# A change to a kernel

A Trainium2 kernel in raw Bass. Each change is traced through the code before it is run; then its result is given, and at the end why.

## The inputs

From the reference program:

~~~python
kernel_name = 'mk_gnn_ffn_d1_gnn_r64_4619fe'
_drawn_inputs = setup_inputs
def setup_inputs(seed: int=0):
    np.random.seed(seed)
    _w = jnp.asarray
    def _rec_inputs():
        import jax
        import jax.numpy as jnp
        _gk = jax.random.key(seed)
        x = -6.415e-05 + 1 * jax.random.normal(jax.random.fold_in(_gk, 1), (10000, 1024), jnp.float32)
        _s = jax.random.randint(jax.random.fold_in(_gk, 2), (1250,), 0, 10000, jnp.int32)
        _d = jax.random.randint(jax.random.fold_in(_gk, 3), (1250,), 0, 10000, jnp.int32)
        _loop = jnp.arange(10000, dtype=jnp.int32)
        src = jnp.concatenate([_s, _d, _loop])
        dst = jnp.concatenate([_d, _s, _loop])
        _o = jnp.argsort(dst, stable=True)
        src = src[_o]
        dst = dst[_o]
        return (x, src, dst)
    x, src, dst = _rec_inputs()
    def _L0_gnn_setup():
        import jax, jax.numpy as jnp
        import numpy as np
        N_NODES = 10000
        N_EDGES = 2500
        DIM = 1024
        key = jax.random.key(seed)
        k1, k2, k3 = jax.random.split(key, 3)
        x = jax.random.normal(k1, (N_NODES, DIM), dtype=jnp.float32)
        edge_index = jax.random.randint(k2, (2, N_EDGES), 0, N_NODES, dtype=jnp.int64)
        W = jax.random.normal(k3, (DIM, DIM), dtype=jnp.float32) * (1.0 / np.sqrt(DIM))
        b = jnp.zeros((DIM,), dtype=jnp.float32)
        return {'x': x, 'edge_index': edge_index, 'W': W, 'b': b}
    _L0_gnn_all = _L0_gnn_setup()
    _L0_gnn_in = {k: v for k, v in _L0_gnn_all.items() if k in ('W', 'b')}
    del _L0_gnn_all
    def _L0_ffn_setup():
        import jax, jax.numpy as jnp
        import numpy as np
        D_MODEL, D_FF, RANK = (1024, 64, 256)
        B, S = (4, 64)
        key = jax.random.key(seed)
        ks = jax.random.split(key, 7)
        return {'x': jax.random.normal(ks[0], (B, S, D_MODEL), dtype=jnp.float32), 'U1': jax.random.normal(ks[1], (D_MODEL, RANK), dtype=jnp.float32) * 0.02, 'V1': jax.random.normal(ks[2], (RANK, D_FF), dtype=jnp.float32) * 0.02, 'b1': jnp.zeros((D_FF,), dtype=jnp.float32), 'U2': jax.random.normal(ks[3], (D_FF, RANK), dtype=jnp.float32) * 0.02, 'V2': jax.random.normal(ks[4], (RANK, D_MODEL), dtype=jnp.float32) * 0.02, 'b2': jnp.zeros((D_MODEL,), dtype=jnp.float32)}
    _L0_ffn_all = _L0_ffn_setup()
    _L0_ffn_in = {k: v for k, v in _L0_ffn_all.items() if k in ('U1', 'V1', 'b1', 'U2', 'V2', 'b2')}
    del _L0_ffn_all
    return {'x': x, 'src': src, 'dst': dst, 'L0_gnn_W': _L0_gnn_in['W'], 'L0_gnn_b': _L0_gnn_in['b'], 'L0_ffn_U1': _L0_ffn_in['U1'], 'L0_ffn_V1': _L0_ffn_in['V1'], 'L0_ffn_b1': _L0_ffn_in['b1'], 'L0_ffn_U2': _L0_ffn_in['U2'], 'L0_ffn_V2': _L0_ffn_in['V2'], 'L0_ffn_b2': _L0_ffn_in['b2']}
def setup_inputs(seed=0):
    import zlib
    import numpy as np
    out = dict(_drawn_inputs(seed))
    spreads = {'L0_gnn_b': (0.0, 0.1), 'L0_ffn_b1': (0.0, 0.8), 'L0_ffn_b2': (0.0, 2.0)}
    factors = {'L0_ffn_U1': 8.0, 'L0_ffn_V1': 8.0, 'L0_ffn_U2': 8.0, 'L0_ffn_V2': 8.0}
    for name, (base, spread) in spreads.items():
        noise = np.random.default_rng([zlib.crc32(name.encode()), seed]).standard_normal(out[name].shape)
        drawn = base * np.exp(spread * noise) if base else spread * noise
        out[name] = jnp.asarray(drawn.astype(out[name].dtype))
    for name, factor in factors.items():
        out[name] = (out[name] * factor).astype(out[name].dtype)
    return out
~~~

## The kernel

This version passes the check below. Parts that the changes do not touch are left out, as marked.

~~~python
from contextlib import ExitStack
import concourse.bass as bass
from concourse import mybir
def gcn_ffn(nc, x, src, dst, W, b, U1, V1, b1, U2, V2, b2, out):
    F32, F32R, F16, I32 = mybir.dt.float32, mybir.dt.float32r, mybir.dt.float16, mybir.dt.int32
    ALU = mybir.AluOpType
    ACT = mybir.ActivationFunctionType
    AX = mybir.AxisListType
    P = 128
    N, D = x.shape
    E = src.shape[0]
    RANK, FF = V1.shape
    EPS = 1e-5
    NT = (N + P - 1) // P
    LAST = N - (NT - 1) * P
    EP = max(p for p in range(1, P + 1) if E % p == 0)
    EC = E // EP
    KC = D // P
    RC = RANK // P
    H2 = D // 2
    SLOTS = P // 2
    WB = 4
    B = 4
    YB = 2
    BIG = 1000.0
    ROOT = -256.0 / 3.0
    LINKS = 9
    GROUP = 5
    assert EC % (2 * GROUP) == 0 and EC >= 4 * GROUP and GROUP * NT <= H2 and N <= 7 * 2048 and D == 1024 and FF <= 64 and H2 == 512
    ctx = ExitStack()
    with ctx:
        def sb(name, shape, dt):
            return ctx.enter_context(nc.sbuf_tensor(name, shape, dt))
        def sem(name):
            return ctx.enter_context(nc.semaphore(name))
        w_hi = sb("w_hi", [P, KC, D], F32R)
        w_lo = sb("w_lo", [P, KC, D], F32R)
        yt_hi = sb("yt_hi", [P, YB, D], F32R)
        yt_lo = sb("yt_lo", [P, YB, D], F32R)
        in_tile = sb("in_tile", [P, NT * EC], F16)
        gn_hi_t = in_tile[:, 0:2 * D].bitcast(F32R)
        in_tile3 = in_tile[:, :].rearrange("p (t c) -> p t c", c=EC)
        shared = sb("shared", [P, 19 * D], F32)
        g_t = shared[:, 0:4 * D].rearrange("p (b d) -> p b d", b=B)
        x_t = shared[:, 4 * D:8 * D].rearrange("p (b d) -> p b d", b=B)
# ... lines 46 to 55 left out
        not_first = shared[:, 0:4 * D].bitcast(F16)[0:EP, 0:NT * EC]
        count = shared[:, 4 * D:8 * D].bitcast(F16)[0:EP, 0:NT * EC]
        count3 = count.rearrange("p (t c) -> p t c", c=EC)
        u1T = shared[:, 4 * D:6 * D].rearrange("p (r n) -> p r n", r=RC)
        v2_t = shared[:, 6 * D:8 * D].rearrange("p (r n) -> p r n", r=RC)
        w_stage = shared[:, 8 * D:12 * D].rearrange("p (k n) -> p k n", k=WB)
        hots = shared[:, 8 * D:12 * D].bitcast(F16)
        node_hot = hots[:, 0:2 * GROUP * P].rearrange("p (b g n) -> p b g n", b=2, g=GROUP)
        loop_hot = hots[:, 2 * D:2 * D + 2 * GROUP * NT].rearrange("p (b g n) -> p b g n", b=2, g=GROUP)
        slot_hot = hots[:, 4 * D:4 * D + 2 * GROUP * SLOTS].rearrange("p (b g n) -> p b g n", b=2, g=GROUP)
        slot_val = hots[:, 5 * D:5 * D + 4 * GROUP * SLOTS].rearrange("p (b g v n) -> p b g v n", b=2, g=GROUP, v=2)
        u1_t = shared[:, 12 * D:14 * D].rearrange("p (k r) -> p k r", k=KC)
        u2_t = shared[:, 14 * D:14 * D + RANK]
        v1_t = shared[:, 14 * D + 256:14 * D + 256 + RC * FF].rearrange("p (r f) -> p r f", r=RC)
        u2T = shared[:, 14 * D + 512:14 * D + 512 + RC * 2 * FF].rearrange("p (r c f) -> p r c f", r=RC, c=2)
        b2_t = shared[:, 15 * D:16 * D]
        edge = [shared[:, 16 * D + i * EC:16 * D + (i + 1) * EC] for i in range(11)]
        tile_i, low_i, shi_e, dst_i, top_i, digit_i = (a.bitcast(I32) for a in edge[0:6])
        tile_f, loop_f, tile_lp, digit1, digit2 = edge[6:11]
        assert NT * EC <= 8 * D and 11 * EC <= 2 * D and KC * RANK <= 2 * D and RC * D <= 2 * D
        assert RC * FF <= 256 and RANK <= 256 and 4 * GROUP * SLOTS <= 2 * D and 2 * GROUP * P <= 2 * D and FF == 64
        gn_r = sb("gn_r", [P, D], F32R)
        uv1 = sb("uv1", [P, KC, 2, FF], F32)
        uv2_a = sb("uv2_a", [P, D], F32R)
        uv2_b = sb("uv2_b", [P, D], F32R)
# ... lines 81 to 84 left out
        tq = sb("tq", [P, NT], F32)
        ident = sb("ident", [P, P], F32)
        below = sb("below", [P, P], F16)
        iota_t = sb("iota_t", [P, NT], F32)
        iota_t16 = sb("iota_t16", [P, NT], F16)
        iota_self = sb("iota_self", [P, NT], F16)
        iota_1 = sb("iota_1", [P, P], F32)
        iota_16 = sb("iota_16", [P, P], F16)
        src_i = sb("src_i", [P, EC + 1], I32)
        didx_e = sb("didx_e", [P, EC + 1], I32)
        low1 = sb("low1", [P, EC], F32)
        tile_nb = sb("tile_nb", [P, EC], F32)
        rank1 = sb("rank1", [P, EC], F32)
# ... lines 98 to 114 left out
        most = sb("most", [P, 1], F32)
        most_row = sb("most_row", [1, 1], F32)
# ... lines 117 to 129 left out
        g_dinv = sb("g_dinv", [P, B], F32)
# ... lines 131 to 143 left out
        ps_a = ctx.enter_context(nc.psum_tensor("ps_a", [P, D], F32))
        ps_z = ctx.enter_context(nc.psum_tensor("ps_z", [P, D], F32))
        ps_t = ctx.enter_context(nc.psum_tensor("ps_t", [P, D], F32))
        ps_q = ctx.enter_context(nc.psum_tensor("ps_q", [P, D], F32))
        dinv_dram = nc.dram_tensor("dinv_dram", [P * NT, 1], F32, kind="Internal").ap()
        src_in, dst_in, u_in, b_in = sem("src_in"), sem("dst_in"), sem("u_in"), sem("b_in")
        w_in = [sem(f"w_in{k}") for k in range(KC)]
        consts = sem("consts")
        prep = sem("prep")
        tiles_ready = sem("tiles_ready")
        mask_ready = sem("mask_ready")
        ident_ready = sem("ident_ready")
        u1T_ps, u1T_sb, u2T_ps, u2T_sb = sem("u1T_ps"), sem("u1T_sb"), sem("u2T_ps"), sem("u2T_sb")
        uv1_ps, uv2_ps, uv_ready = sem("uv1_ps"), sem("uv2_ps"), sem("uv_ready")
        w_hi_ready, w_lo_ready = sem("w_hi_ready"), sem("w_lo_ready")
        count_in, base_ready = sem("count_in"), sem("base_ready")
        scanned, digits_ready = sem("scanned"), sem("digits_ready")
        b2_in, uv2_part, slot_val_ready = sem("b2_in"), sem("uv2_part"), sem("slot_val_ready")
        tq_ready, digits_ps = sem("tq_ready"), sem("digits_ps")
        hot_ready, hot_used = sem("hot_ready"), sem("hot_used")
        slot_ready, slot_used = sem("slot_ready"), sem("slot_used")
        most_ready, most_ps = sem("most_ready"), sem("most_ps")
        over_ready = sem("over_ready")
        tables_ready = sem("tables_ready")
        dinv_out = sem("dinv_out")
        g_zero = sem("g_zero")
# ... lines 170 to 182 left out
        o_idx, o_in, o_din, o_chain, o_ready, o_used = (sem(n) for n in ("o_idx", "o_in", "o_din", "o_chain", "o_ready", "o_used"))
        block = ctx.enter_context(nc.Block())
        def tile(m, j, shift):
            j += shift
            return m + j // B, j % B
        def number(m, j):
            return m * B + j
        def steps(eng, step):
            first, last = 2, (NT - 5) // B
            for i in range(-2, B * first):
                step(i // B, i % B)
            with eng.Fori(first, last) as m:
                for j in range(B):
                    step(m, j)
            for i in range(B * last, NT + 2):
                step(i // B, i % B)
        def exists(m, j):
            return not isinstance(m, int) or 0 <= number(m, j) < NT
        def wait(eng, s, value):
            if not isinstance(value, int) or value > 0:
                eng.wait_ge(s, value)
        @block.sync
        def _(sp):
# ... lines 206 to 209 left out
            sp.dma_start(v1_t, V1.rearrange("(r p) f -> p r f", p=P)).then_inc(u_in, 16)
            sp.dma_start(v2_t, V2.rearrange("(r p) n -> p r n", p=P)).then_inc(u_in, 16)
            for half in range(2):
                sp.dma_start(b1_t[half * FF:(half + 1) * FF, :], b1.rearrange("(f o) -> f o", o=1)).then_inc(b_in, 16)
            for row in (64, 96):
                sp.dma_start(b2_t[row:row + 1, :], b2.rearrange("(o n) -> o n", o=1)).then_inc(b2_in, 16)
            for k in range(KC):
                if k >= WB:
                    sp.wait_ge(w_lo_ready, k - WB + 1)
                sp.dma_start(w_stage[:, k % WB, :], W[k * P:(k + 1) * P, :]).then_inc(w_in[k], 16)
            def load(m, j):
                rows = LAST if isinstance(m, int) and number(m, j) == NT - 1 else P
                wait(sp, x1_ready, number(m, j) - B + 1)
                sp.dma_start(x_t[0:rows, j, :], x[bass.ds(number(m, j) * P, rows), :]).then_inc(x_in[j], 16)
            sp.wait_ge(most_ready, 1)
            for t in range(B):
                load(0, t)
# ... lines 227 to 243 left out
        def _(pool):
# ... lines 245 to 257 left out
            pool.memset(h_b[:, :].bitcast(F32), 1.0).then_inc(h_one, 1)
            pool.memset(uv2_b[:, :].bitcast(F32), 0.0).then_inc(h_one, 1)
            for k in range(KC):
                pool.wait_ge(w_hi_ready, k + 1)
                pool.tensor_tensor(w_lo[:, k, :], w_stage[:, k % WB, :], w_hi[:, k, :].bitcast(F32),
                                   ALU.subtract).then_inc(w_lo_ready, 1)
            pool.memset(g_dinv[:, :], 0.0).then_inc(g_zero, 1)
            pool.wait_ge(scanned, 1)
            pool.memset(shared[:, 0:B * D], 0.0).then_inc(g_zero, 1)
            def slot_values(q):
                for r in range(2):
                    g = q * 2 + r
                    wait(pool, slot_used, g - 1)
                    pool.wait_ge(slot_ready, g + 1)
                    for v, digit in enumerate((digit1, digit2)):
                        pool.tensor_tensor(slot_val[0:EP, r, :, v, :], slot_hot[0:EP, r],
                                           digit[0:EP, bass.ds(g * GROUP, GROUP), None].to_broadcast([EP, GROUP, SLOTS]),
                                           ALU.mult).then_inc(slot_val_ready, 1)
            slot_values(0)
            with pool.Fori(1, EC // (2 * GROUP)) as q:
                slot_values(q)
            pool.wait_ge(tables_ready, 1)
            pool.memset(in_tile[:, 0:2 * D].bitcast(F32), 0.0).then_inc(g_zero, 1)
            last_row = pool.to_reg(N - 1)
            last_dinv = pool.to_reg(P * NT - 1)
# ... lines 283 to 318 left out
            def general(m, j):
                t = number(m, j)
                with pool.Fori(0, EC // 2) as q:
                    for r in range(2):
                        n = t * EC + q * 2 + r
                        pool.wait_ge(o_idx, n * 2 + 2)
                        pool.wait_ge(o_ready, n + 1)
                        stage_edges(q * 2 + r + 1, 1 - r)
                        pool.indirect_dma_start(
                            out=og_t[0:EP, :], out_offset=None, in_=x,
                            in_offset=bass.IndirectOffsetOnAxis(ap=o_src[0:EP, r:r + 1], axis=0),
                            bounds_check=last_row, oob_is_err=False).then_inc(o_in, 16)
                        pool.indirect_dma_start(
                            out=o_dinv[0:EP, :], out_offset=None, in_=dinv_dram,
                            in_offset=bass.IndirectOffsetOnAxis(ap=o_didx[0:EP, r:r + 1], axis=0),
                            bounds_check=last_dinv, oob_is_err=False).then_inc(o_din, 16)
# ... lines 335 to 362 left out
                main(False)
        @block.scalar
        def _(act):
            act.wait_ge(u1T_ps, 1)
            act.copy(u1T[:, 0, :], ps_t[:, :]).then_inc(u1T_sb, 1)
            act.copy(u1T[:, 1, :], ps_q[:, :]).then_inc(u1T_sb, 1)
            act.wait_ge(u2T_ps, 1)
            for c in range(2):
                act.copy(u2T[:, :, c, :], ps_z[:, 0:RC * FF].rearrange("p (r f) -> p r f", r=RC)).then_inc(u2T_sb, 1)
            for k in range(KC):
                act.wait_ge(w_in[k], 16)
                act.copy(w_hi[:, k, :], w_stage[:, k % WB, :]).then_inc(w_hi_ready, 1)
            act.wait_ge(uv1_ps, 1)
            for c in range(2):
                act.copy(uv1[:, :, c, :], ps_t[:, 0:KC * FF].rearrange("p (k f) -> p k f", k=KC)).then_inc(uv_ready, 1)
            act.wait_ge(uv2_ps, 1)
            act.copy(uv2_a[:, :], ps_q[:, :]).then_inc(uv_ready, 1)
            act.wait_ge(b2_in, 32)
            act.wait_ge(h_one, 2)
            for row in (64, 96):
                act.copy(uv2_b[row:row + 1, :], b2_t[row:row + 1, :]).then_inc(uv_ready, 1)
            def high_rows(m, j):
                t = number(m, j)
                act.wait_ge(gn_ready, t + 1)
                wait(act, gn_lo, t)
                act.copy(gn_hi_t[SLOTS:P, :], gn_t[SLOTS:P, :]).then_inc(gn_hi, 1)
            def own_rows(m, j):
                t = number(m, j)
# ... lines 391 to 436 left out
        def _(dve):
            n = 0
            def chain(ins):
                nonlocal n
                n += 1
                ins.then_inc(prep, 1)
                dve.wait_ge(prep, n)
# ... lines 444 to 473 left out
            dve.tensor_scalar(digit1[e, :], digit_i[e, :], 0.0, None, ALU.add)
            dve.scalar_tensor_tensor(digit2[e, :], top_i[e, :], 256.0, low1[e, :], ALU.mult,
                                     ALU.add).then_inc(digits_ready, 1)
            dve.scalar_tensor_tensor(tile_lp[e, :], loop_f[e, :], BIG, tile_f[e, :], ALU.mult,
                                     ALU.add)
            chain(dve.scalar_tensor_tensor(tile_nb[e, :], loop_f[e, :], -BIG, tile_f[e, :], ALU.mult, ALU.add))
            dve.tensor_copy(didx_e[e, EC:EC + 1], didx_e[e, 0:1])
            dve.wait_ge(consts, 5)
            dve.tensor_tensor(in_tile3[e], iota_t[e, :, None].to_broadcast([EP, NT, EC]),
                              tile_nb[e, None, :].to_broadcast([EP, NT, EC]), ALU.is_equal).then_inc(tiles_ready, 1)
            dve.wait_ge(tiles_ready, 1)
            dve.wait_ge(uv2_ps, 1)
            dve.tensor_copy(count, in_tile[e, :]).then_inc(count_in, 1)
            dve.wait_ge(base_ready, 1)
            chain(dve.tensor_reduce(base_t[:, :], ps_a[:, 0:NT * GROUP].rearrange("p (t g) -> p t g", g=GROUP), AX.X, ALU.add))
            dve.tensor_scalar(base_t[:, :], base_t[:, :], 1024.0, None, ALU.min).then_inc(count_in, 1)
            dve.wait_ge(count_in, 2)
            chain(dve.tensor_tensor(count3[:, :, 0:1], count3[:, :, 0:1], base_t[e, :, None], ALU.add))
            dve.wait_ge(mask_ready, 2)
            dve.tensor_tensor_scan(count, not_first, count, 0.0, ALU.mult, ALU.add).then_inc(scanned, 1)
            dve.wait_ge(scanned, 1)
            chain(dve.tensor_tensor(count, count, in_tile[e, :], ALU.mult))
            left = NT
            while left > 1:
                low, left = left // 2, (left + 1) // 2
                chain(dve.tensor_tensor(count[:, 0:low * EC], count[:, 0:low * EC],
                                        count[:, left * EC:(left + low) * EC], ALU.add))
            dve.memset(most[:, :], 0.0)
            chain(dve.tensor_copy(rank1[e, :], count[:, 0:EC]))
            dve.tensor_reduce(most[e, :], rank1[e, :], AX.X, ALU.max).then_inc(most_ready, 1)
            dve.wait_ge(uv_ready, 5)
            dve.tensor_tensor(uv2_b[0:FF, :], ps_q[0:FF, :], uv2_a[0:FF, :].bitcast(F32),
                              ALU.subtract).then_inc(uv2_part, 1)
            dve.tensor_tensor(uv2_b[96:97, :], b2_t[96:97, :], uv2_b[96:97, :].bitcast(F32),
                              ALU.subtract).then_inc(uv2_part, 1)
            dve.wait_ge(w_lo_ready, KC)
            def slot_rows(q):
                for r in range(2):
                    g = q * 2 + r
                    wait(dve, slot_val_ready, g * 2 - 2)
                    dve.tensor_tensor(slot_hot[e, r], iota_16[e, None, 0:SLOTS].to_broadcast([EP, GROUP, SLOTS]),
                                      rank1[e, bass.ds(g * GROUP, GROUP), None].to_broadcast([EP, GROUP, SLOTS]),
                                      ALU.is_equal).then_inc(slot_ready, 1)
            def hot_rows(q):
                for r in range(2):
                    g = q * 2 + r
                    wait(dve, hot_used, g - 1)
                    for rows, iota, value in ((node_hot, iota_16, low1), (loop_hot, iota_self, tile_lp)):
                        width = iota.shape[1]
                        dve.tensor_tensor(rows[e, r], iota[e, None, :].to_broadcast([EP, GROUP, width]),
                                          value[e, bass.ds(g * GROUP, GROUP), None].to_broadcast([EP, GROUP, width]),
                                          ALU.is_equal).then_inc(hot_ready, 1)
            slot_rows(0)
            hot_rows(0)
            with dve.Fori(1, EC // (2 * GROUP)) as q:
                slot_rows(q)
                hot_rows(q)
            dve.wait_ge(hot_used, EC // GROUP)
            chain(dve.tensor_scalar(loops1[:, :], ps_z[:, H2:H2 + NT], 1.0, None, ALU.add))
            chain(dve.tensor_tensor(deg[:, :], loops1[:, :], ps_z[:, 0:NT], ALU.add))
            inverse_root(deg[:, :], dinv_a[:, :], dinv_y[:, :], chain)
# ... lines 535 to 537 left out
            dve.scalar_tensor_tensor(own_bi[:, :], dinv2[:, :], -1.0 / ROOT, loops1[:, :], ALU.mult,
                                     ALU.mult).then_inc(prep, 1)
            n += 1
            dve.wait_ge(slot_used, EC // GROUP)
            dve.tensor_copy(tq[:, :], ps_a[:, H2:H2 + NT]).then_inc(tq_ready, 1)
            dve.wait_ge(digits_ps, 1)
            first, second = ps_t[:, 0:NT], ps_t[:, H2:H2 + NT]
            dve.tensor_scalar(empty[:, :], second, 0.0, float(1 << 20), ALU.is_equal, ALU.mult)
# ... lines 546 to 552 left out
            chain(dve.tensor_scalar(nb_lo[:, :], nb_from[:, :], P - 1, None, ALU.bitwise_and))
            dve.scalar_tensor_tensor(nb_didx[:, :], nb_lo[:, :], float(NT), nb_hi[:, :], ALU.mult,
                                     ALU.add).then_inc(tables_ready, 1)
            dve.wait_ge(tables_ready, 1)
            dve.wait_ge(most_ps, 1)
            chain(dve.tensor_reduce(most_row[:, :], ps_q[0:1, 0:P], AX.X, ALU.max))
            dve.tensor_scalar(over_i[:, :], most_row[:, :], float(SLOTS), None, ALU.is_gt).then_inc(over_ready, 1)
            dve.wait_ge(b_in, 48)
            def links(s, start):
                done = [0]
                def link(ins):
                    done[0] += 1
                    ins.then_inc(s, 1)
                    dve.wait_ge(s, start + done[0])
                return link
# ... lines 568 to 614 left out
            def hidden_low(m, j):
                t = number(m, j)
                dve.wait_ge(h_hi, t + 1)
                dve.tensor_tensor(h_a[FF:P, :], h_t[FF:P, :], h_a[FF:P, :].bitcast(F32),
                                  ALU.subtract).then_inc(h_ready, 1)
# ... lines 620 to 665 left out
            def main(over):
                def step(m, j):
                    tm, tj = tile(m, j, 1)
                    if exists(tm, tj):
                        if over:
                            general(tm, tj)
                        mix(tm, tj, over)
                    tm, tj = tile(m, j, -2)
                    if exists(tm, tj):
                        hidden_low(tm, tj)
                    if exists(*tile(m, j, -1)) or exists(*tile(m, j, 2)):
                        coefs(m, j)
                    for shift, what in ((2, neighbour_rows), (1, low_part), (-2, result), (0, add_bias)):
                        tm, tj = tile(m, j, shift)
                        if exists(tm, tj):
                            what(tm, tj)
                if over:
                    dve.sem_inc(o_ready, 1)
                steps(dve, step)
# ... lines 685 to 691 left out
        def _(pe):
# ... lines 693 to 718 left out
            def turns(turn):
                turn(0)
                with pe.Fori(1, EC // (2 * GROUP) - 1) as q:
                    turn(q)
                turn(EC // (2 * GROUP) - 1)
            def is_at(c, value):
                return isinstance(c, int) and c == value
            def degrees(q):
                for r in range(2):
                    g = q * 2 + r
                    pe.wait_ge(hot_ready, g * 2 + 2)
                    for k in range(GROUP):
                        c = g * GROUP + k
                        pe.matmul(ps_z[:, 0:NT], node_hot[0:EP, r, k, :], in_tile3[0:EP, :, bass.ds(c, 1)],
                                  start=is_at(c, 0), stop=is_at(c, EC - 1))
                        mm = pe.matmul(ps_z[:, H2:H2 + NT], node_hot[0:EP, r, k, :], loop_hot[0:EP, r, k, :],
                                       start=is_at(c, 0), stop=is_at(c, EC - 1))
                    mm.then_inc(hot_used, 1)
            def slots(q):
                for r in range(2):
                    g = q * 2 + r
                    pe.wait_ge(slot_val_ready, g * 2 + 2)
                    for k in range(GROUP):
                        c = g * GROUP + k
                        mm = pe.matmul(ps_a[:, H2:H2 + NT], slot_val[0:EP, r, k], in_tile3[0:EP, :, bass.ds(c, 1)],
                                       start=is_at(c, 0), stop=is_at(c, EC - 1))
                    mm.then_inc(slot_used, 1)
            def both(q):
                degrees(q)
                slots(q)
            turns(both)
            pe.wait_ge(tq_ready, 1)
            pe.wait_ge(uv_ready, 3)
            for bank, digit in enumerate((ident[:, 0:SLOTS], ident[:, SLOTS:P])):
                for half in range(2):
                    mm = pe.matmul(ps_t[half * SLOTS:(half + 1) * SLOTS, bank * H2:bank * H2 + NT], digit, tq[:, :],
                                   start=True, stop=True)
            mm.then_inc(digits_ps, 1)
            pe.wait_ge(most_ready, 1)
            pe.wait_ge(uv2_part, 2)
            pe.transpose(ps_q[0:1, 0:P], most[:, :], ident[:, :]).then_inc(most_ps, 1)
            pe.wait_ge(w_hi_ready, KC)
            pe.wait_ge(w_lo_ready, KC)
            def neighbours(m, j):
                t = number(m, j)
                pe.wait_ge(gn_lo, t + 1)
                pe.wait_ge(spread_ready, t + 1)
                wait(pe, y_ready, t)
                for h in range(2):
                    mm = pe.matmul(ps_a[:, h * H2:(h + 1) * H2], spread[:, j, :], gn_r[:, h * H2:(h + 1) * H2],
                                   start=True, stop=True)
                mm.then_inc(nb_sum, 1)
            def general(m, j):
                t = number(m, j)
                with pe.Fori(0, EC) as c:
                    pe.wait_ge(o_ready, t * EC + c + 2)
                    for h in range(2):
                        mm = pe.matmul(ps_a[:, h * H2:(h + 1) * H2], o_hot[0:EP, :], on_t[0:EP, h * H2:(h + 1) * H2],
                                       start=False, stop=True, skip_group_check=True)
                    mm.then_inc(o_used, 1)
            def product(m, j, part):
                t = number(m, j)
                if part == 0:
                    pe.wait_ge(yT_lo, t + 1)
                    wait(pe, z_biased, t * 2)
                chunks, halves = range(part * KC // 4, (part + 1) * KC // 4), range(2)
                for k, h in ([(k, h) for k in chunks for h in halves] if part < 3 else
                             [(k, h) for h in halves for k in chunks]):
                    lhs_hi, lhs_lo = yt_hi[:, j % YB, k * P:(k + 1) * P], yt_lo[:, j % YB, k * P:(k + 1) * P]
                    for a, w in ((lhs_hi, w_hi), (lhs_hi, w_lo), (lhs_lo, w_hi)):
                        mm = pe.matmul(ps_z[:, h * H2:(h + 1) * H2], a, w[:, k, h * H2:(h + 1) * H2],
                                       start=(k == 0 and a is lhs_hi and w is w_hi),
                                       stop=(k == KC - 1 and a is lhs_lo))
                    if k == KC - 1:
                        mm.then_inc(z_ps, 1)
            def turn_y(m, j):
                t = number(m, j)
                pe.wait_ge(y_ready, t + 1)
                wait(pe, h_gelu, t - 2)
                for k in range(KC):
                    mm = pe.transpose(ps_t[:, k * P:(k + 1) * P], y_t[:, k * P:(k + 1) * P], ident[:, :])
                mm.then_inc(yT_ps, 1)
            def turn_x(m, j):
                t = number(m, j)
                pe.wait_ge(x1n_ready, t + 1)
                if isinstance(m, int):
                    wait(pe, yT_lo, min(t + 3, NT))
                else:
                    pe.wait_ge(yT_lo, t + 3)
                for k in range(KC):
                    mm = pe.transpose(ps_t[:, k * P:(k + 1) * P], x1n_t[:, k * P:(k + 1) * P], ident[:, :])
                mm.then_inc(xT_ps, 1)
            def ffn_in(m, j):
                t = number(m, j)
                pe.wait_ge(xT_ready, t + 1)
                for k in range(KC):
                    mm = pe.matmul(ps_t[:, 0:P], uv1[:, k], xt_t[:, k * P:(k + 1) * P],
                                   start=(k == 0), stop=(k == KC - 1))
                mm.then_inc(h_ps, 1)
            def ffn_out(m, j):
                t = number(m, j)
                pe.wait_ge(h_ready, t * 2 + 2)
                wait(pe, out_ready, t)
                for h in range(2):
                    cols = slice(h * H2, (h + 1) * H2)
                    pe.matmul(ps_q[:, cols], h_a[:, :], uv2_a[:, cols], start=True, stop=False)
                    mm = pe.matmul(ps_q[:, cols], h_b[:, :], uv2_b[:, cols], start=False, stop=True)
                mm.then_inc(q_ps, 1)
            def main(over):
                def step(m, j):
                    now, after, before, past = (m, j), tile(m, j, 1), tile(m, j, -1), tile(m, j, -2)
                    if exists(*after):
                        neighbours(*after)
                        if over:
                            general(*after)
                    if exists(*now):
                        product(*now, 0)
                    if exists(*after):
                        turn_y(*after)
                    if exists(*now):
                        product(*now, 1)
                    if exists(*past):
                        ffn_out(*past)
                    if exists(*now):
                        product(*now, 2)
                    if exists(*before):
                        turn_x(*before)
                    if exists(*now):
                        product(*now, 3)
                    if exists(*before):
                        ffn_in(*before)
                steps(pe, step)
            pe.wait_ge(over_ready, 1)
            over = pe.value_load(over_i[0:1, 0:1], min_val=0, max_val=1)
            with pe.If(over > 0):
# ... lines 854 to 856 left out
_INS = ["x", "src", "dst", "L0_gnn_W", "L0_gnn_b", "L0_ffn_U1", "L0_ffn_V1", "L0_ffn_b1", "L0_ffn_U2", "L0_ffn_V2",
        "L0_ffn_b2"]
def kernel(**inputs):
# ... lines 860 to 864 left out
    for name in _INS:
        a = np.ascontiguousarray(inputs[name])
        arrays[f"in_{name}"] = a
        args.append(nc.dram_tensor(f"in_{name}", a.shape, mybir.dt.from_np(a.dtype), kind="ExternalInput").ap())
    out = nc.dram_tensor("out", inputs["x"].shape, mybir.dt.float32, kind="ExternalOutput").ap()
# ... lines 870 to 873 left out
~~~

## The check

Each version is built for the chip and then run in the instruction-level simulator with its race detector on. The run must end, and the outputs must be finite and agree with the reference within bounds. A version can fail by a data race, a semaphore race, a deadlock, NaN or inf, wrong values, a read of memory that it has not written, or a refusal by the build. The simulator fills memory that was never written with NaN and refuses most reads of bytes that still belong to an earlier tile.

## Change 1, to the kernel above

~~~diff
--- before.py
+++ after.py
@@ -37,9 +37,9 @@
         w_lo = sb("w_lo", [P, KC, D], F32R)
         yt_hi = sb("yt_hi", [P, YB, D], F32R)
         yt_lo = sb("yt_lo", [P, YB, D], F32R)
-        in_tile = sb("in_tile", [P, NT * EC], F16)
+        in_tile = sb("in_tile", [P, max(NT * EC, 6 * D)], F16)
         gn_hi_t = in_tile[:, 0:2 * D].bitcast(F32R)
-        in_tile3 = in_tile[:, :].rearrange("p (t c) -> p t c", c=EC)
+        in_tile3 = in_tile[:, 0:NT * EC].rearrange("p (t c) -> p t c", c=EC)
         shared = sb("shared", [P, 19 * D], F32)
         g_t = shared[:, 0:4 * D].rearrange("p (b d) -> p b d", b=B)
         x_t = shared[:, 4 * D:8 * D].rearrange("p (b d) -> p b d", b=B)
@@ -56,24 +56,27 @@
         not_first = shared[:, 0:4 * D].bitcast(F16)[0:EP, 0:NT * EC]
         count = shared[:, 4 * D:8 * D].bitcast(F16)[0:EP, 0:NT * EC]
         count3 = count.rearrange("p (t c) -> p t c", c=EC)
-        u1T = shared[:, 4 * D:6 * D].rearrange("p (r n) -> p r n", r=RC)
-        v2_t = shared[:, 6 * D:8 * D].rearrange("p (r n) -> p r n", r=RC)
-        w_stage = shared[:, 8 * D:12 * D].rearrange("p (k n) -> p k n", k=WB)
+        u1T = shared[:, 8 * D:10 * D].rearrange("p (r n) -> p r n", r=RC)
+        v2_t = shared[:, 10 * D:12 * D].rearrange("p (r n) -> p r n", r=RC)
+        w_stage = shared[:, 12 * D:16 * D].rearrange("p (k n) -> p k n", k=WB)
         hots = shared[:, 8 * D:12 * D].bitcast(F16)
         node_hot = hots[:, 0:2 * GROUP * P].rearrange("p (b g n) -> p b g n", b=2, g=GROUP)
-        loop_hot = hots[:, 2 * D:2 * D + 2 * GROUP * NT].rearrange("p (b g n) -> p b g n", b=2, g=GROUP)
         slot_hot = hots[:, 4 * D:4 * D + 2 * GROUP * SLOTS].rearrange("p (b g n) -> p b g n", b=2, g=GROUP)
         slot_val = hots[:, 5 * D:5 * D + 4 * GROUP * SLOTS].rearrange("p (b g v n) -> p b g v n", b=2, g=GROUP, v=2)
         u1_t = shared[:, 12 * D:14 * D].rearrange("p (k r) -> p k r", k=KC)
-        u2_t = shared[:, 14 * D:14 * D + RANK]
-        v1_t = shared[:, 14 * D + 256:14 * D + 256 + RC * FF].rearrange("p (r f) -> p r f", r=RC)
-        u2T = shared[:, 14 * D + 512:14 * D + 512 + RC * 2 * FF].rearrange("p (r c f) -> p r c f", r=RC, c=2)
-        b2_t = shared[:, 15 * D:16 * D]
-        edge = [shared[:, 16 * D + i * EC:16 * D + (i + 1) * EC] for i in range(11)]
+        b2_t = shared[:, 18 * D:19 * D]
+        SMALL = 16 * D + 14 * EC
+        u2_t = shared[:, SMALL:SMALL + RANK]
+        v1_t = shared[:, SMALL + RANK:SMALL + RANK + RC * FF].rearrange("p (r f) -> p r f", r=RC)
+        u2T = shared[:, SMALL + 384:SMALL + 384 + RC * 2 * FF].rearrange("p (r c f) -> p r c f", r=RC, c=2)
+        loop_hot = shared[:, 0:4 * D].bitcast(F16)[0:EP, 0:NT * EC].rearrange("p (g n) -> p g n", g=EC // GROUP)
+        edge = [shared[:, 16 * D + i * EC:16 * D + (i + 1) * EC] for i in range(14)]
         tile_i, low_i, shi_e, dst_i, top_i, digit_i = (a.bitcast(I32) for a in edge[0:6])
-        tile_f, loop_f, tile_lp, digit1, digit2 = edge[6:11]
-        assert NT * EC <= 8 * D and 11 * EC <= 2 * D and KC * RANK <= 2 * D and RC * D <= 2 * D
-        assert RC * FF <= 256 and RANK <= 256 and 4 * GROUP * SLOTS <= 2 * D and 2 * GROUP * P <= 2 * D and FF == 64
+        tile_f, loop_f = edge[6:8]
+        tile_lp = edge[8]
+        tile_nb16, low16, rank16, digit1, digit2 = (a.bitcast(F16)[:, 0:EC] for a in edge[9:14])
+        assert NT * EC <= 8 * D and 14 * EC + 640 <= 2 * D and KC * RANK <= 2 * D and KC == 8 and RC * D <= 2 * D
+        assert RC * FF <= 128 and RANK <= 256 and 4 * GROUP * SLOTS <= 2 * D and 2 * GROUP * P <= 2 * D and FF == 64
         gn_r = sb("gn_r", [P, D], F32R)
         uv1 = sb("uv1", [P, KC, 2, FF], F32)
         uv2_a = sb("uv2_a", [P, D], F32R)
@@ -158,7 +161,8 @@
         w_hi_ready, w_lo_ready = sem("w_hi_ready"), sem("w_lo_ready")
         count_in, base_ready = sem("count_in"), sem("base_ready")
         scanned, digits_ready = sem("scanned"), sem("digits_ready")
-        b2_in, uv2_part, slot_val_ready = sem("b2_in"), sem("uv2_part"), sem("slot_val_ready")
+        b2_in, uv2_part = sem("b2_in"), sem("uv2_part")
+        slot_val_ready, loop_dist, loop_ready = sem("slot_val_ready"), sem("loop_dist"), sem("loop_ready")
         tq_ready, digits_ps = sem("tq_ready"), sem("digits_ps")
         hot_ready, hot_used = sem("hot_ready"), sem("hot_used")
         slot_ready, slot_used = sem("slot_ready"), sem("slot_used")
@@ -214,9 +218,11 @@
             for row in (64, 96):
                 sp.dma_start(b2_t[row:row + 1, :], b2.rearrange("(o n) -> o n", o=1)).then_inc(b2_in, 16)
             for k in range(KC):
+                if k == 2:
+                    sp.wait_ge(u1T_ps, 1)
                 if k >= WB:
                     sp.wait_ge(w_lo_ready, k - WB + 1)
-                sp.dma_start(w_stage[:, k % WB, :], W[k * P:(k + 1) * P, :]).then_inc(w_in[k], 16)
+                sp.dma_start(w_stage[:, (k + 2) % WB, :], W[k * P:(k + 1) * P, :]).then_inc(w_in[k], 16)
             def load(m, j):
                 rows = LAST if isinstance(m, int) and number(m, j) == NT - 1 else P
                 wait(sp, x1_ready, number(m, j) - B + 1)
@@ -259,11 +265,8 @@
             pool.memset(uv2_b[:, :].bitcast(F32), 0.0).then_inc(h_one, 1)
             for k in range(KC):
                 pool.wait_ge(w_hi_ready, k + 1)
-                pool.tensor_tensor(w_lo[:, k, :], w_stage[:, k % WB, :], w_hi[:, k, :].bitcast(F32),
+                pool.tensor_tensor(w_lo[:, k, :], w_stage[:, (k + 2) % WB, :], w_hi[:, k, :].bitcast(F32),
                                    ALU.subtract).then_inc(w_lo_ready, 1)
-            pool.memset(g_dinv[:, :], 0.0).then_inc(g_zero, 1)
-            pool.wait_ge(scanned, 1)
-            pool.memset(shared[:, 0:B * D], 0.0).then_inc(g_zero, 1)
             def slot_values(q):
                 for r in range(2):
                     g = q * 2 + r
@@ -276,6 +279,9 @@
             slot_values(0)
             with pool.Fori(1, EC // (2 * GROUP)) as q:
                 slot_values(q)
+            pool.memset(g_dinv[:, :], 0.0).then_inc(g_zero, 1)
+            pool.wait_ge(hot_used, EC // GROUP)
+            pool.memset(shared[:, 0:B * D], 0.0).then_inc(g_zero, 1)
             pool.wait_ge(tables_ready, 1)
             pool.memset(in_tile[:, 0:2 * D].bitcast(F32), 0.0).then_inc(g_zero, 1)
             last_row = pool.to_reg(N - 1)
@@ -363,15 +369,19 @@
                 main(False)
         @block.scalar
         def _(act):
+            def split_w(k):
+                act.wait_ge(w_in[k], 16)
+                act.copy(w_hi[:, k, :], w_stage[:, (k + 2) % WB, :]).then_inc(w_hi_ready, 1)
+            for k in range(2):
+                split_w(k)
             act.wait_ge(u1T_ps, 1)
             act.copy(u1T[:, 0, :], ps_t[:, :]).then_inc(u1T_sb, 1)
             act.copy(u1T[:, 1, :], ps_q[:, :]).then_inc(u1T_sb, 1)
             act.wait_ge(u2T_ps, 1)
             for c in range(2):
                 act.copy(u2T[:, :, c, :], ps_z[:, 0:RC * FF].rearrange("p (r f) -> p r f", r=RC)).then_inc(u2T_sb, 1)
-            for k in range(KC):
-                act.wait_ge(w_in[k], 16)
-                act.copy(w_hi[:, k, :], w_stage[:, k % WB, :]).then_inc(w_hi_ready, 1)
+            for k in range(2, 4):
+                split_w(k)
             act.wait_ge(uv1_ps, 1)
             for c in range(2):
                 act.copy(uv1[:, :, c, :], ps_t[:, 0:KC * FF].rearrange("p (k f) -> p k f", k=KC)).then_inc(uv_ready, 1)
@@ -381,6 +391,23 @@
             act.wait_ge(h_one, 2)
             for row in (64, 96):
                 act.copy(uv2_b[row:row + 1, :], b2_t[row:row + 1, :]).then_inc(uv_ready, 1)
+            for k in range(4, KC):
+                split_w(k)
+            act.wait_ge(consts, 5)
+            act.wait_ge(digits_ready, 2)
+            act.wait_ge(scanned, 1)
+            parts = 4
+            for part in range(parts):
+                first, end = EC // GROUP * part // parts, EC // GROUP * (part + 1) // parts
+                with act.Fori(first, end) as g:
+                    for k in range(GROUP):
+                        dist = act.activation(loop_hot[:, bass.ds(g, 1), k * NT:(k + 1) * NT], iota_self[0:EP, None, :],
+                                              ACT.Abs, bias=tile_lp[0:EP, bass.ds(g * GROUP + k, 1)], scale=-1.0)
+                    dist.then_inc(loop_dist, 1)
+                act.wait_ge(loop_dist, end)
+                with act.Fori(first, end) as g:
+                    act.activation(loop_hot[:, bass.ds(g, 1), :], loop_hot[:, bass.ds(g, 1), :], ACT.Relu,
+                                   bias=iota_1[0:EP, 0:1], scale=-1.0).then_inc(loop_ready, 1)
             def high_rows(m, j):
                 t = number(m, j)
                 act.wait_ge(gn_ready, t + 1)
@@ -474,16 +501,16 @@
             dve.tensor_scalar(digit1[e, :], digit_i[e, :], 0.0, None, ALU.add)
             dve.scalar_tensor_tensor(digit2[e, :], top_i[e, :], 256.0, low1[e, :], ALU.mult,
                                      ALU.add).then_inc(digits_ready, 1)
-            dve.scalar_tensor_tensor(tile_lp[e, :], loop_f[e, :], BIG, tile_f[e, :], ALU.mult,
-                                     ALU.add)
+            dve.scalar_tensor_tensor(tile_nb16[e, :], loop_f[e, :], -BIG, tile_f[e, :], ALU.mult, ALU.add)
             chain(dve.scalar_tensor_tensor(tile_nb[e, :], loop_f[e, :], -BIG, tile_f[e, :], ALU.mult, ALU.add))
+            dve.wait_ge(consts, 5)
+            dve.tensor_tensor(in_tile3[e], iota_t16[e, :, None].to_broadcast([EP, NT, EC]),
+                              tile_nb16[e, None, :].to_broadcast([EP, NT, EC]), ALU.is_equal).then_inc(tiles_ready, 1)
+            dve.scalar_tensor_tensor(tile_lp[e, :], loop_f[e, :], BIG, tile_f[e, :], ALU.mult, ALU.add)
+            dve.tensor_copy(low16[e, :], low1[e, :]).then_inc(digits_ready, 1)
             dve.tensor_copy(didx_e[e, EC:EC + 1], didx_e[e, 0:1])
-            dve.wait_ge(consts, 5)
-            dve.tensor_tensor(in_tile3[e], iota_t[e, :, None].to_broadcast([EP, NT, EC]),
-                              tile_nb[e, None, :].to_broadcast([EP, NT, EC]), ALU.is_equal).then_inc(tiles_ready, 1)
             dve.wait_ge(tiles_ready, 1)
-            dve.wait_ge(uv2_ps, 1)
-            dve.tensor_copy(count, in_tile[e, :]).then_inc(count_in, 1)
+            dve.tensor_copy(count, in_tile[e, 0:NT * EC]).then_inc(count_in, 1)
             dve.wait_ge(base_ready, 1)
             chain(dve.tensor_reduce(base_t[:, :], ps_a[:, 0:NT * GROUP].rearrange("p (t g) -> p t g", g=GROUP), AX.X, ALU.add))
             dve.tensor_scalar(base_t[:, :], base_t[:, :], 1024.0, None, ALU.min).then_inc(count_in, 1)
@@ -492,42 +519,38 @@
             dve.wait_ge(mask_ready, 2)
             dve.tensor_tensor_scan(count, not_first, count, 0.0, ALU.mult, ALU.add).then_inc(scanned, 1)
             dve.wait_ge(scanned, 1)
-            chain(dve.tensor_tensor(count, count, in_tile[e, :], ALU.mult))
+            chain(dve.tensor_tensor(count, count, in_tile[e, 0:NT * EC], ALU.mult))
             left = NT
             while left > 1:
                 low, left = left // 2, (left + 1) // 2
                 chain(dve.tensor_tensor(count[:, 0:low * EC], count[:, 0:low * EC],
                                         count[:, left * EC:(left + low) * EC], ALU.add))
             dve.memset(most[:, :], 0.0)
+            dve.tensor_copy(rank16[e, :], count[:, 0:EC])
             chain(dve.tensor_copy(rank1[e, :], count[:, 0:EC]))
             dve.tensor_reduce(most[e, :], rank1[e, :], AX.X, ALU.max).then_inc(most_ready, 1)
-            dve.wait_ge(uv_ready, 5)
-            dve.tensor_tensor(uv2_b[0:FF, :], ps_q[0:FF, :], uv2_a[0:FF, :].bitcast(F32),
-                              ALU.subtract).then_inc(uv2_part, 1)
-            dve.tensor_tensor(uv2_b[96:97, :], b2_t[96:97, :], uv2_b[96:97, :].bitcast(F32),
-                              ALU.subtract).then_inc(uv2_part, 1)
-            dve.wait_ge(w_lo_ready, KC)
+            dve.wait_ge(uv2_ps, 1)
             def slot_rows(q):
                 for r in range(2):
                     g = q * 2 + r
                     wait(dve, slot_val_ready, g * 2 - 2)
                     dve.tensor_tensor(slot_hot[e, r], iota_16[e, None, 0:SLOTS].to_broadcast([EP, GROUP, SLOTS]),
-                                      rank1[e, bass.ds(g * GROUP, GROUP), None].to_broadcast([EP, GROUP, SLOTS]),
+                                      rank16[e, bass.ds(g * GROUP, GROUP), None].to_broadcast([EP, GROUP, SLOTS]),
                                       ALU.is_equal).then_inc(slot_ready, 1)
             def hot_rows(q):
                 for r in range(2):
                     g = q * 2 + r
                     wait(dve, hot_used, g - 1)
-                    for rows, iota, value in ((node_hot, iota_16, low1), (loop_hot, iota_self, tile_lp)):
-                        width = iota.shape[1]
-                        dve.tensor_tensor(rows[e, r], iota[e, None, :].to_broadcast([EP, GROUP, width]),
-                                          value[e, bass.ds(g * GROUP, GROUP), None].to_broadcast([EP, GROUP, width]),
-                                          ALU.is_equal).then_inc(hot_ready, 1)
+                    dve.tensor_tensor(node_hot[e, r], iota_16[e, None, :].to_broadcast([EP, GROUP, P]),
+                                      low16[e, bass.ds(g * GROUP, GROUP), None].to_broadcast([EP, GROUP, P]),
+                                      ALU.is_equal).then_inc(hot_ready, 1)
             slot_rows(0)
             hot_rows(0)
             with dve.Fori(1, EC // (2 * GROUP)) as q:
                 slot_rows(q)
                 hot_rows(q)
+            dve.wait_ge(slot_used, EC // GROUP)
+            dve.tensor_copy(tq[:, :], ps_a[:, H2:H2 + NT]).then_inc(tq_ready, 1)
             dve.wait_ge(hot_used, EC // GROUP)
             chain(dve.tensor_scalar(loops1[:, :], ps_z[:, H2:H2 + NT], 1.0, None, ALU.add))
             chain(dve.tensor_tensor(deg[:, :], loops1[:, :], ps_z[:, 0:NT], ALU.add))
@@ -538,8 +561,6 @@
             dve.scalar_tensor_tensor(own_bi[:, :], dinv2[:, :], -1.0 / ROOT, loops1[:, :], ALU.mult,
                                      ALU.mult).then_inc(prep, 1)
             n += 1
-            dve.wait_ge(slot_used, EC // GROUP)
-            dve.tensor_copy(tq[:, :], ps_a[:, H2:H2 + NT]).then_inc(tq_ready, 1)
             dve.wait_ge(digits_ps, 1)
             first, second = ps_t[:, 0:NT], ps_t[:, H2:H2 + NT]
             dve.tensor_scalar(empty[:, :], second, 0.0, float(1 << 20), ALU.is_equal, ALU.mult)
@@ -553,10 +574,14 @@
             chain(dve.tensor_scalar(nb_lo[:, :], nb_from[:, :], P - 1, None, ALU.bitwise_and))
             dve.scalar_tensor_tensor(nb_didx[:, :], nb_lo[:, :], float(NT), nb_hi[:, :], ALU.mult,
                                      ALU.add).then_inc(tables_ready, 1)
-            dve.wait_ge(tables_ready, 1)
             dve.wait_ge(most_ps, 1)
-            chain(dve.tensor_reduce(most_row[:, :], ps_q[0:1, 0:P], AX.X, ALU.max))
+            chain(dve.tensor_reduce(most_row[:, :], ps_t[0:1, 2 * P:3 * P], AX.X, ALU.max))
             dve.tensor_scalar(over_i[:, :], most_row[:, :], float(SLOTS), None, ALU.is_gt).then_inc(over_ready, 1)
+            dve.wait_ge(uv_ready, 4)
+            dve.tensor_tensor(uv2_b[0:FF, :], ps_q[0:FF, :], uv2_a[0:FF, :].bitcast(F32),
+                              ALU.subtract).then_inc(uv2_part, 1)
+            dve.tensor_tensor(uv2_b[96:97, :], b2_t[96:97, :], uv2_b[96:97, :].bitcast(F32),
+                              ALU.subtract).then_inc(uv2_part, 1)
             dve.wait_ge(b_in, 48)
             def links(s, start):
                 done = [0]
@@ -675,7 +700,7 @@
                         hidden_low(tm, tj)
                     if exists(*tile(m, j, -1)) or exists(*tile(m, j, 2)):
                         coefs(m, j)
-                    for shift, what in ((2, neighbour_rows), (1, low_part), (-2, result), (0, add_bias)):
+                    for shift, what in ((1, low_part), (2, neighbour_rows), (-2, result), (0, add_bias)):
                         tm, tj = tile(m, j, shift)
                         if exists(tm, tj):
                             what(tm, tj)
@@ -726,12 +751,14 @@
             def degrees(q):
                 for r in range(2):
                     g = q * 2 + r
-                    pe.wait_ge(hot_ready, g * 2 + 2)
+                    pe.wait_ge(hot_ready, g + 1)
+                    pe.wait_ge(loop_ready, g + 1)
                     for k in range(GROUP):
                         c = g * GROUP + k
                         pe.matmul(ps_z[:, 0:NT], node_hot[0:EP, r, k, :], in_tile3[0:EP, :, bass.ds(c, 1)],
                                   start=is_at(c, 0), stop=is_at(c, EC - 1))
-                        mm = pe.matmul(ps_z[:, H2:H2 + NT], node_hot[0:EP, r, k, :], loop_hot[0:EP, r, k, :],
+                        mm = pe.matmul(ps_z[:, H2:H2 + NT], node_hot[0:EP, r, k, :],
+                                       loop_hot[:, bass.ds(g, 1), k * NT:(k + 1) * NT],
                                        start=is_at(c, 0), stop=is_at(c, EC - 1))
                     mm.then_inc(hot_used, 1)
             def slots(q):
@@ -747,16 +774,15 @@
                 degrees(q)
                 slots(q)
             turns(both)
+            pe.wait_ge(uv_ready, 3)
+            pe.wait_ge(most_ready, 1)
+            pe.transpose(ps_t[0:1, 2 * P:3 * P], most[:, :], ident[:, :]).then_inc(most_ps, 1)
             pe.wait_ge(tq_ready, 1)
-            pe.wait_ge(uv_ready, 3)
             for bank, digit in enumerate((ident[:, 0:SLOTS], ident[:, SLOTS:P])):
                 for half in range(2):
                     mm = pe.matmul(ps_t[half * SLOTS:(half + 1) * SLOTS, bank * H2:bank * H2 + NT], digit, tq[:, :],
                                    start=True, stop=True)
             mm.then_inc(digits_ps, 1)
-            pe.wait_ge(most_ready, 1)
-            pe.wait_ge(uv2_part, 2)
-            pe.transpose(ps_q[0:1, 0:P], most[:, :], ident[:, :]).then_inc(most_ps, 1)
             pe.wait_ge(w_hi_ready, KC)
             pe.wait_ge(w_lo_ready, KC)
             def neighbours(m, j):
@@ -776,20 +802,19 @@
                         mm = pe.matmul(ps_a[:, h * H2:(h + 1) * H2], o_hot[0:EP, :], on_t[0:EP, h * H2:(h + 1) * H2],
                                        start=False, stop=True, skip_group_check=True)
                     mm.then_inc(o_used, 1)
-            def product(m, j, part):
-                t = number(m, j)
-                if part == 0:
+            def product(m, j, start, stop):
+                t = number(m, j)
+                order = [(k, h) for k in range(KC - 2) for h in range(2)] + [(k, h) for h in range(2) for k in (KC - 2, KC - 1)]
+                products = [(k, h, part) for k, h in order for part in range(3)]
+                if start == 0:
                     pe.wait_ge(yT_lo, t + 1)
                     wait(pe, z_biased, t * 2)
-                chunks, halves = range(part * KC // 4, (part + 1) * KC // 4), range(2)
-                for k, h in ([(k, h) for k in chunks for h in halves] if part < 3 else
-                             [(k, h) for h in halves for k in chunks]):
-                    lhs_hi, lhs_lo = yt_hi[:, j % YB, k * P:(k + 1) * P], yt_lo[:, j % YB, k * P:(k + 1) * P]
-                    for a, w in ((lhs_hi, w_hi), (lhs_hi, w_lo), (lhs_lo, w_hi)):
-                        mm = pe.matmul(ps_z[:, h * H2:(h + 1) * H2], a, w[:, k, h * H2:(h + 1) * H2],
-                                       start=(k == 0 and a is lhs_hi and w is w_hi),
-                                       stop=(k == KC - 1 and a is lhs_lo))
-                    if k == KC - 1:
+                for k, h, part in products[start:stop]:
+                    y_part = (yt_hi, yt_hi, yt_lo)[part][:, j % YB, k * P:(k + 1) * P]
+                    w_part = (w_hi, w_lo, w_hi)[part][:, k, h * H2:(h + 1) * H2]
+                    last = k == KC - 1 and part == 2
+                    mm = pe.matmul(ps_z[:, h * H2:(h + 1) * H2], y_part, w_part, start=(k == 0 and part == 0), stop=last)
+                    if last:
                         mm.then_inc(z_ps, 1)
             def turn_y(m, j):
                 t = number(m, j)
@@ -817,6 +842,8 @@
                 mm.then_inc(h_ps, 1)
             def ffn_out(m, j):
                 t = number(m, j)
+                if isinstance(m, int) and t == 0:
+                    pe.wait_ge(uv2_part, 2)
                 pe.wait_ge(h_ready, t * 2 + 2)
                 wait(pe, out_ready, t)
                 for h in range(2):
@@ -832,21 +859,23 @@
                         if over:
                             general(*after)
                     if exists(*now):
-                        product(*now, 0)
+                        product(*now, 0, 12)
                     if exists(*after):
                         turn_y(*after)
                     if exists(*now):
-                        product(*now, 1)
+                        product(*now, 12, 25)
                     if exists(*past):
                         ffn_out(*past)
                     if exists(*now):
-                        product(*now, 2)
+                        product(*now, 25, 39)
                     if exists(*before):
                         turn_x(*before)
                     if exists(*now):
-                        product(*now, 3)
+                        product(*now, 39, 48)
                     if exists(*before):
                         ffn_in(*before)
+                if over:
+                    pe.sem_inc(o_used, 1)
                 steps(pe, step)
             pe.wait_ge(over_ready, 1)
             over = pe.value_load(over_i[0:1, 0:1], min_val=0, max_val=1)
~~~

### Trace

1. Hunks in order.
- `in_tile` width becomes `max(NT*EC, 6*D)`, and its views are cut to `NT*EC`.
- `u1T` and `v2_t` move to 8D..12D, `w_stage` to 12D..16D, and `b2_t` to 18D..19D. `u2_t`, `v1_t` and `u2T` move to `SMALL`. `loop_hot` becomes one full table in 0..4D. `edge` grows to 14, with F16 views.
- Semaphores `loop_dist` and `loop_ready` are new.
- SP waits `u1T_ps` at k=2 and uses slots `(k+2)%WB`.
- Pool does `w_lo` on those slots, and its two memsets move behind `hot_used`.
- ACT splits W in three pieces and builds `loop_hot` by Abs and Relu.
- DVE uses F16 compares, its waits move, `uv2_part` comes later, and its `uv_ready` wait is 4.
- DVE main swaps `low_part` and `neighbour_rows`.
- PE changes the `degrees` waits, moves the `most` transpose to `ps_t`, slices `product` by index, waits `uv2_part` in `ffn_out`, and adds `sem_inc(o_used, 1)`.

2. Constants. N=10000, E=12500, EP=125, EC=100, NT=79, LAST=16, KC=8, RC=2. `NT*EC`=7900 exceeds 6144, so `in_tile` keeps its size. `14*EC+640`=2040 ≤ 2048. `SMALL`=16D+1400: u2 spans 1400..1656, v1 1656..1784, u2T 1784..2040, all inside 16D..18D and past edge[13], which ends at 1400.

3. Does W staging overwrite `u1_t` (12D..14D)? Chunks 0 and 1 take slots 2 and 3, at 14D..16D, now free. Chunk 2 takes slot 0 at 12D behind `sp.wait_ge(u1T_ps, 1)`; chunk 3 follows it. `u1T_ps` follows the transposes that read `u1_t`. Chunk 4 reuses slot 2 after `w_lo_ready`≥1, chunk 7 reuses slot 1 after 4. Pool and ACT index with the same `(k + 2) % WB`. Closed.

4. Are `u1T`/`v2_t` overwritten by the hots? `slot_hot` starts at 10D, `node_hot` at 8D. DVE waits `uv2_ps` just before `slot_rows`, the wait that formerly protected the same operands from `count`. `count` at 4D..8D now has no earlier tenant, so its lost `uv2_ps` wait is not needed.

5. Is `loop_hot` in 0..4D safe? 7900 F16 fit in 8192. Its former tenant `not_first` is last read by the scan, and ACT waits `scanned` 1. Pool zeroes 0..4D only after `hot_used` 20, which follows every PE read of `loop_hot`. `x_t` is elsewhere.

6. Are the `loop_hot` values right? ACT computes |tile_lp − iota_self|, then relu(1 − that). The operands are integers, around 1000 plus a tile for loops, and differences near 1078 are exact in F16. Equality gives 1, anything else 0, provided `iota_1[:, 0]` is 1. Its fill is left out; inclusive ranks matched through `iota_16`, and the name `low1`, point to a start at 1. `tile_lp` is written before `low16`, whose increment makes `digits_ready` 2, and ACT waits for 2. DVE is a strict FIFO, as the Trainium skill's TensorE page says in its queue-depth note.

7. Loop counts of that table. Parts are groups 0..5, 5..10, 10..15, 15..20. Five `loop_dist` increments per part, waits at 5, 10, 15, 20 meet exactly. Relu works in place after that wait; the next part writes other columns. PE waits `loop_ready` g+1: 1 at g=0, 11 at g=10, 20 at g=19. `[:, bass.ds(g,1), k*NT:(k+1)*NT]` is 79 columns, matching `ps_z[:, H2:H2+NT]`.

8. F16 digits and tables. `digit2` stays below 2048 for N≤14336 and was already multiplied into an F16 tile. `tile_nb16` is at least −1000, exact. `iota_t16` is filled in lines left out; the five iota tensors match `consts` 5, but this is not shown.

9. Hot counts. `hot_ready` now rises once per group, and PE waits g+1. DVE's `hot_used` wait g−1 frees buffer r: group 2 waits 1, group 19 waits 18. Correct.

10. Is there a cycle? DVE's hot loop waits for PE, PE for ACT's `loop_ready`, ACT for W chunks 4..7, these for Pool's `w_lo`, and Pool only for ACT's `w_hi`. ACT also needs `scanned`, which DVE reaches before the hot loop. No cycle. The dropped `w_lo_ready` wait on DVE returns through `slot_val_ready` from group 2 on, since Pool issues slot values after all `w_lo`.

11. Does `uv_ready` 4 admit a race? Increments are two for uv1, one for uv2_a, then row 64 (4) and row 96 (5). DVE reads `uv2_b[96:97]`, so 4 alone does not cover row 96. Yet DVE earlier waited `hot_used` 20, which needs PE after `loop_ready` 20, raised by ACT instructions issued long after the row-96 copy. The same skill note makes ACT a strict FIFO, so that copy is ordered first. Closed transitively.

12. The `most` transpose goes to `ps_t[0:1, 256:384]`, bank 0, after `uv_ready` 3, so ACT has read uv1. The digits matmuls write columns 0..79 of that bank; per the Trainium skill's PSUM page, a starting matmul clears bits and not data. DVE reads only after `digits_ps` and `most_ps`, and PE's next `ps_t` write is beyond `over_ready`. No collision. PE now writes `ps_q` no more until `ffn_out`, where t=0 comes in the unrolled i=2 and waits `uv2_part` 2.

13. `product`: 36 entries for k 0..5, then h0 entries 36..41 and h1 entries 42..47. Slices 0:12, 12:25, 25:39, 39:48 cover all once, and both `z_ps` increments fall in the last.

14. Does the DVE swap deadlock? `low_part(t+1)` needs `turn_y(t+1)`, which needs this step's mix and `product(t)` entries 0..11, enabled by the previous step. `neighbour_rows(t+2)` is needed by the next PE step. The shown PE side does not need the old order; both bodies are left out.

15. `pe.sem_inc(o_used, 1)` shifts counts whose waits are left out, but only where `over` is set. Mean non-loop edges per tile is about 32, far below 64, so that branch should not run.

16. `b2_t` at 18D..19D is now read late. Which main-phase buffer lives there, and who writes it, is left out. DVE's own main writes come after the read; a Pool or ACT writer cannot be judged.

17. Weighing. No fault on the printed lines. The riskiest new access is row 96 of `uv2_b` under `uv_ready` 4, closed by `dve.wait_ge(hot_used, EC // GROUP)` behind ACT's `loop_ready`. What remains is the hidden tenant of 18D..19D and hidden iota fills. The forecast is a pass.

Verdict before the run: it passes the check (chance of passing: 79 in 100).

### Result

The version passed the check.

## Why change 1 passed

A near version failed with a data race:

~~~text
PsumBankConflict: PSUM bank conflict (core 0): DVE READ(ps_t) and the earlier PE WRITE(ps_t) both use PSUM bank 4, partitions 0-31, and nothing orders them: the earlier instruction is PE instruction #363 and engine DVE is only synchronized with PE instructions through #362.
Prior Instruction I-7450 :  PE Matmult wait:S[most_ready]>=1 out=[dt.float32@ps_t_set+256:[[1024, 1], [1, 128]]] in=[dt.float32@ident_set:[[128, 128], [1, 128]], dt.float32@most_set:[[1, 128], [1, 1]]] start_tensor_calc=True stop_tensor_calc=True is_transpose=True tile_size=(128, 32) tile_position=(0, 0)  update:S[most_ps]++1
[cut]
~~~

From that version to this one (the hunks that bear on the fault; one other is left out):

~~~diff
--- before.py
+++ after.py
@@ -771,6 +775,8 @@
                 slots(q)
             turns(both)
+            pe.wait_ge(uv_ready, 3)
+            pe.wait_ge(most_ready, 1)
+            pe.transpose(ps_t[0:1, 2 * P:3 * P], most[:, :], ident[:, :]).then_inc(most_ps, 1)
             pe.wait_ge(tq_ready, 1)
-            pe.wait_ge(uv_ready, 3)
             for bank, digit in enumerate((ident[:, 0:SLOTS], ident[:, SLOTS:P])):
                 for half in range(2):
@@ -778,6 +784,4 @@
                                    start=True, stop=True)
             mm.then_inc(digits_ps, 1)
-            pe.wait_ge(most_ready, 1)
-            pe.transpose(ps_t[0:1, 2 * P:3 * P], most[:, :], ident[:, :]).then_inc(most_ps, 1)
             pe.wait_ge(w_hi_ready, KC)
             pe.wait_ge(w_lo_ready, KC)
~~~

The easiest place to break was `ps_t[0:1, 2 * P:3 * P]`, the new home of the `most` transpose. It shares a PSUM bank with `first`, which is `ps_t[:, 0:NT]`. DVE goes on to the tables after `dve.wait_ge(digits_ps, 1)` alone; `dve.wait_ge(most_ps, 1)` comes only after them.

In the passing version the transpose is issued before the four digits matmuls. The increment of `digits_ps` sits on the last of these. By the Trainium skill's TensorE page, matmuls complete in program order, so that one wait also covers the transpose.

The near version issued the transpose after `mm.then_inc(digits_ps, 1)`. Its message says so: the transpose is PE instruction #363 (I-7450), and DVE is synchronized only through #362, likely the last digits matmul. The message names only a DVE read of `ps_t` in bank 4, partitions 0-31. That is likely the read of `first`, since `second` starts at `H2`, in the next bank; the instruction itself is in left-out lines.

The columns differ, 256 to 383 against 0 to 78. The rule, in the message and the skill's PSUM page alike, goes by bank and quadrant. In the kernel before the change the transpose wrote `ps_q`, so this pair did not exist.

On a chip. No chip run of this version is shown, and a pass in the simulator leaves that open.

The trace in hindsight. The forecast was right. Step 12 examined the deciding place, but its ground is false: "DVE reads only after `digits_ps` and `most_ps`". The table reads wait for `digits_ps` 1 only, and `most_ps` is waited for after them. What closes the place, the transpose standing ahead of the digits matmuls on PE, is not stated. Step 1 misreads one hunk: only the memset of `shared[:, 0:B * D]` moves behind `hot_used`; the `g_dinv` memset stands before that wait, which bears on nothing here. Step 11's count holds: row 96 raises `uv_ready` to 5, and `hot_used` 20 behind `loop_ready` 20 covers it.

Steps 6 and 8 rested on unseen iota fills, step 14 on unseen bodies, and step 16 on the unseen tenant of 18D to 19D. The pass settles these for the simulated run. The branch in step 15 stayed a guess, not run as far as the page shows.

To carry over. When a TensorE result moves into a PSUM bank that another engine reads, check for each of that engine's reads of the bank that the semaphore guarding it is raised, directly or through a chain of waits, by a TensorE matmul, transpose or drain at or after the new write, not merely by a trailing nop or `sem_inc`, or that the new write waits for the read. Disjoint columns and a later wait on the new write's own semaphore do not protect it.
